# A change to a kernel

A Trainium2 kernel in raw Bass. Each change is traced through the code before it is run; then its result is given, and at the end why.

## The inputs

From the reference program:

~~~python
kernel_name = 'mk_cond_seq_d2_seqx_r4_09f540'
~~~

The reference program's inputs, by name, type and shape:

~~~text
x: float32 [16, 256, 512]
cond_2048: float32 [16, 512]
pos_BxS: int32 [16, 256]
L0_cond_W_ada: float32 [1024, 512]
L0_cond_b_ada: float32 [1024]
L0_cond_Wq: float32 [512, 512]
L0_cond_Wkd: float32 [128, 512]
L0_cond_Wku: float32 [128, 128]
L0_cond_Wvu: float32 [128, 128]
L0_cond_Wo: float32 [512, 512]
L1_cond_ln1_w: float32 [512]
L1_cond_ln1_tw: float32 [512, 512]
L1_cond_ln2_w: float32 [512]
L1_cond_ln2_tw: float32 [512, 512]
L1_cond_Wq: float32 [512, 512]
L1_cond_Wk: float32 [64, 512]
L1_cond_Wv: float32 [64, 512]
L1_cond_Wo: float32 [512, 512]
L1_cond_Wg: float32 [2048, 512]
L1_cond_Wu: float32 [2048, 512]
L1_cond_Wd: float32 [512, 2048]
~~~

## The kernel

This version passes the check below. Parts that the changes do not touch are left out, as marked.

~~~python
from contextlib import ExitStack
import numpy as np
import concourse.bass as bass
from concourse import mybir
ALU = mybir.AluOpType
ACT = mybir.ActivationFunctionType
AX = mybir.AxisListType
F32 = mybir.dt.float32
F16 = mybir.dt.float16
I32 = mybir.dt.int32
P = 128
SEQS, TOK, D = 16, 256, 512
TILES = TOK // P
CH = D // P
FF = 2048
FCH = FF // P
H0, KV0, HD0 = 16, 4, 32
H1, HD1 = 8, 64
LAT = 128
WINDOW, GLOBAL = 64, 64
LN_EPS, RMS_EPS = 1e-5, 1e-6
WS = 64.0
HS = 1.0 / 16.0
NEG = 1.0e30
K_OWN, K_NEAR = P, WINDOW + 1
K_TWO = K_OWN + K_NEAR
ROWS0 = 3 * HD0
TAB = 3 * HD1 // 2
ROUND = 1.5 * 2.0 ** 23
TWO_PI_1, TWO_PI_2 = 6.28125, 0.00193500518798828125
TWO_PI_3 = float(2 * np.pi - TWO_PI_1 - TWO_PI_2)
PI_IN = 3.1415925
PAIR = 2
NP = SEQS // PAIR
BOTH = range(PAIR)
PTOK = PAIR * TOK
DT = PAIR * TILES
UNIT = [
    [(s, 0, [(4 * g + j, j * P, P) for j in range(4)]) for g in range(4) for s in BOTH]
    + [(s, 1, [(2 * k + j, 2 * j * P, K_TWO) for j in range(2)]) for k in range(8) for s in BOTH],
    [(s, t, [(2 * k + j, j * TOK, TOK) for j in range(2)])
     for t in range(TILES) for k in range(4) for s in BOTH]]
UNITS = [len(units) for units in UNIT]
LAG = 2
FIRST_OF = [{(s, t): min(j for j, (s_, t_, _) in enumerate(units) if (s_, t_) == (s, t))
             for s in BOTH for t in range(TILES)} for units in UNIT]
LAST_OF = [{(s, t): max(j for j, (s_, t_, _) in enumerate(units) if (s_, t_) == (s, t))
            for s in BOTH for t in range(TILES)} for units in UNIT]
NORM_AT = [{LAST_OF[layer][s, 0] + LAG: s for s in BOTH} for layer in range(2)]
FILL_AT = [{LAST_OF[layer][s, 0] + LAG + 3: s for s in BOTH} for layer in range(2)]
def unit_uses(layer):
    uses = []
    for j in range(UNITS[layer]):
        uses.append((f"unit{layer}", j))
        if j in FILL_AT[layer]:
            uses.append((f"heads{layer}", FILL_AT[layer][j], 0))
    return uses + [(f"heads{layer}", s, 1) for s in BOTH]
T_ORDER = ([("fill0", s, b) for s in BOTH for b in range(2)] + [("keys0", s) for s in BOTH]
           + [("stack0", s, t, b) for t in range(TILES) for s in BOTH for b in range(2)]
           + unit_uses(0) + [("fill2", s, b) for s in BOTH for b in range(2)]
           + [("keys1", s) for s in BOTH]
           + [("stack1", s, t) for t in range(TILES) for s in BOTH]
           + unit_uses(1) + [("fill4", s, b) for s in BOTH for b in range(2)])
T_USE = {name: m for m, name in enumerate(T_ORDER)}
T_USES = len(T_ORDER)
HI_ORDER = [name for name in T_ORDER if name[0][:4] not in ("keys", "stac")]
HI_USE = {name: m for m, name in enumerate(HI_ORDER)}
HI_USES = len(HI_ORDER)
S_ORDER = ([(("lat", s), ("lat_low", 2, s + 1)) for s in BOTH]
           + [use for s in BOTH for use in ((("kv", s), ("rope_terms", 12, s + 1)),
                                            (("near", s), ("near_low", 2, s + 1)))]
           + [(("unit0", j), ("terms_made", sum(UNITS), j + 1)) for j in range(UNITS[0])]
           + [(("out0", s, t), ("mid_ready", 8, 2 * t + s + 1)) for t in range(TILES) for s in BOTH]
           + [(("kv1", s), ("rope_terms", 12, 6 + s + 1)) for s in BOTH]
           + [(("unit1", j), ("terms_made", sum(UNITS), UNITS[0] + j + 1))
              for j in range(UNITS[1])]
           + [(("out1", s, t), ("mid_ready", 8, 4 + 2 * t + s + 1))
              for t in range(TILES) for s in BOTH])
S_USE = {name: m for m, (name, _) in enumerate(S_ORDER)}
S_USES = len(S_ORDER)
PARTS = 4 * FCH + 8 * DT
def both(name, first, second):
    return [(f"{name}.0", first), (f"{name}.1", second)]
PLAN = (both("fill0", 0, 0) + both("lat", 3, 2) + both("query0", 0, 0) + both("kv", 1, 1)
        + both("keys", 3, 1) + both("query1", 1, 0) + both("stack0", 4, 1) + both("stack1", 3, 2)
        + [("scores0", 4)] + [(f"unit0_{j}", 1 + (j % 2)) for j in range(24)]
        + both("out0a", 0, 0) + both("heads0", 0, 0) + both("out0b", 2, 0)
        + both("fill2", 3, 1) + both("kv1", 2, 0) + both("query2", 1, 0)
        + both("keys1", 1, 1) + both("query3", 0, 0) + both("stack2", 2, 1) + both("stack3", 2, 1)
        + [("scores1", 3)] + [(f"unit1_{j}", j % 2) for j in range(16)]
        + both("out1a", 0, 0) + both("heads1", 0, 0) + both("out1b", 2, 0)
        + both("fill4", 3, 1))
PLAN.append(("end", PARTS - sum(parts for _, parts in PLAN)))
BEFORE = {name: sum(parts for _, parts in PLAN[:m + 1]) for m, (name, _) in enumerate(PLAN)}
PREVIOUS = dict(zip([name for name, _ in PLAN], [None] + [name for name, _ in PLAN]))
LN_STATS, LN_APPLY = {"unit1_3": 0, "unit1_5": 1}, {"unit1_7": 0, "unit1_9": 1}
PIECE = 512
PIECES_AT = {"first": range(0, 6), "query0.0": range(6, 10), "query1.0": range(10, 11),
             "unit0_1": range(11, 12), "unit0_4": range(12, 13), "unit0_7": range(13, 14),
             "unit0_8": range(14, 15), "unit0_15": range(15, 16), "unit0_17": range(16, 17),
             "unit0_20": range(17, 18), "unit0_23": range(18, 19)}
SLABS = [2, 3, 4, 5, 6, 7, 0, 1]
BIG = [f"slab{q}" for q in SLABS] + [f"wd{c}" for c in range(CH)]
HIGHS_AT = {"kv.0": ["slab2"], "keys.0": ["slab3"], "stack1.0": ["slab4"],
            "scores0": ["slab5"], "unit0_2": ["slab6"], "unit0_6": ["slab7"],
            "unit0_10": ["slab0"], "unit0_14": ["slab1"], "unit0_18": ["wd0"],
            "unit0_22": ["wd1"], "fill2.0": ["wd2"], "fill2.1": ["wd3"]}
LOWS_AT = {"unit0_0": BIG[1:10], "kv1.0": BIG[10:]}
CONDITION_AT, GAINS_AT, SINES_AT = {"query0.0": 2, "kv.0": 3}, "stack0.0", "kv.1"
def parts_at(step):
    return range(BEFORE.get(PREVIOUS[step], 0), BEFORE[step])
def chunks_at(step, done):
    return [f for f in range(FCH) if 4 * f + done - 1 in parts_at(step)]
def tiles_at(step):
    return [t for t in range(DT) if 4 * FCH + 8 * (t + 1) - 1 in parts_at(step)]
def count(n, per, k):
    i, off = n
    return off * per + k if i is None else i * per + (off * per + k)
def need(eng, sem, value):
    if isinstance(value, int) and value <= 0:
        return
    eng.wait_ge(sem, value)
def need_apart(eng, sem, value, met):
    if isinstance(value, int):
        need(eng, sem, value)
        return
    value = eng.to_reg(value)
    eng.wait_ge(*met)
    eng.wait_ge(sem, value)
def sequence(n, s):
    i, off = n
    return PAIR * off + s if i is None else i * PAIR + (PAIR * off + s)
def before(n, use, uses):
    return (n, use - 2) if use >= 2 else ((n[0], n[1] - 1), use - 2 + uses)
def build(nc, x, cond_t, pos_t, w_ada_t, b_ada_t, wq0_t, wkd_t, wku_t, wvu_t, wo0_t, ln1_w, tw1_t,
          ln2_w, tw2_t, wq1_t, wk1_t, wv1_t, wo1_t, wg_t, wu_t, wd_t, mask_c, rope0_c, freq_c,
          rope1, wgu, out):
    with ExitStack() as ctx:
        def sb(name, shape, dt=F32):
            return ctx.enter_context(nc.sbuf_tensor(name, shape, dt))
        def sem(name):
            return ctx.enter_context(nc.semaphore(name))
        def sems(name):
            return [sem(f"{name}{s}") for s in BOTH]
        def halves(name, shape):
            return tuple(sb(name + half, shape, F16) for half in ("_hi", "_lo"))
        def weight(name, chunks, cols):
            return halves(name, [P, chunks, cols])
# ... lines 149 to 156 left out
        RING = 4
# ... lines 158 to 164 left out
        mlp_t = (mlp[:, 0], mlp[:, 1])
        lat = [halves(f"lat{s}", [P, WINDOW + TOK]) for s in BOTH]
        stack = [sb(f"stack{s}", [P, 2048], F16) for s in BOTH]
        q_t = [sb(f"q_t{s}", [P, H0, TOK], F16) for s in BOTH]
# ... lines 169 to 174 left out
        SLOTS = LAG + 1
# ... lines 176 to 205 left out
        def bank(name):
            return ctx.enter_context(nc.psum_tensor(name, [P, 512], F32))
# ... lines 208 to 212 left out
        STAGES = 4
# ... lines 214 to 264 left out
        def wide(ap):
            return ap.rearrange("(c p) n -> p c n", p=P)
        raw = {"ada0": (2, [(wide(w_ada_t)[:, :, 0:D], CH, D, 0)]),
               "ada1": (3, [(wide(w_ada_t)[:, :, D:2 * D], CH, D, 0)]),
               "kv": (0, [(wide(wkd_t), CH, LAT, 0), (wku_t, 1, P, CH * LAT),
                          (wvu_t, 1, P, CH * LAT + P)]),
               "wq0": (1, [(wide(wq0_t), CH, D, 0)]),
# ... lines 272 to 277 left out
        for k, key in enumerate(BIG):
            at = int(key[-1])
            raw[key] = (1 + k % 3, [(wide(wd_t[at * D:(at + 1) * D, :]), CH, D, 0)]
                        if key[:2] == "wd" else
# ... lines 282 to 288 left out
        CONDITIONS = ["ada0", "ada1", "tw1", "tw2"]
        PIECE_OF = [("kv", wkd, 0, 0, 512), ("kv", wkv0, 0, 512, 256)] + [
# ... lines 291 to 293 left out
        def staged(key):
            return stage[:, raw[key][0], :]
        def split_wait(eng, key):
            if key in CONDITIONS:
                eng.wait_ge(cond_used, CONDITIONS.index(key) + 1)
            elif key in BIG:
                eng.wait_ge(big_split, BIG.index(key) + 1)
            else:
                eng.wait_ge(raw_split, max(m for m, p in enumerate(PIECE_OF) if p[0] == key) + 1)
        def flat(ap):
            return ap[:].rearrange("p c n -> p (c n)")
        def piece_views(piece, half):
            key, w, to, at, n = PIECE_OF[piece]
            slot = staged(key)
            if w is None:
                n = CH * HD1
                return [(slot[:, j * n:(j + 1) * n].rearrange("p (c k) -> p c k", c=CH),
                         wkv1[half][:, :, j * HD1:(j + 1) * HD1]) for j in range(2)]
            return [(slot[:, at:at + n], flat(w[half])[:, to:to + n])]
        early = [flat(half).rearrange("p (f m a c n) -> p f m a c n", f=RING, m=2, a=2, c=CH)
                 for half in wd]
        def chunk(f, staging=True):
            if staging and RING <= f < 3 * RING:
                return early[f // RING - 1][:, f % RING]
            return ring[:, f % RING]
        def big_views(key, half):
            slot, at = staged(key), int(key[-1])
            if key[:2] == "wd":
                return [(slot, flat(wd[half])[:, at * CH * D:(at + 1) * CH * D])]
            src = slot.rearrange("p (m c f k) -> p m f c k", m=2, c=CH, f=2)
            return [(src[:, m, f], chunk(2 * at + f)[:, m, half])
                    for f in range(2) for m in range(2)]
# ... lines 326 to 330 left out
        def _(sp):
            def load(key):
                slot, parts = raw[key]
                for k in older[key]:
                    split_wait(sp, k)
                for src, chunks, cols, at in parts:
                    dst = stage[:, slot, at:at + chunks * cols]
                    if chunks > 1:
                        dst = dst.rearrange("p (c n) -> p c n", c=chunks)
                    sp.dma_start(dst, src).then_inc(raw_in[slot], 16)
            def chunks_out(q):
                split_wait(sp, f"slab{q}")
                for f in (2 * q, 2 * q + 1):
                    done = ring_in[f] if f < RING else chunk_out[q]
                    sp.dma_start(wgu[f], chunk(f).rearrange("p m a c n -> p (m a c n)")).then_inc(
                        done, 16)
            def table_store(half):
                tiles = SEQS * TILES // 2
                sp.wait_ge(table_made, half + 1)
                sp.dma_start(rope1[half * tiles:(half + 1) * tiles].rearrange("t p n -> p t n"),
                             table[half].rearrange("p (t n) -> p t n", t=tiles)).then_inc(
                                 table_out, 16)
            def load_x(n, s):
                sp.dma_start(x_in[:, s], x_dram[sequence(n, s)]).then_inc(x_arrived[s], 16)
            def load_rope(n, s):
                sp.dma_start(rope1_sb[:, s], rope_tab[sequence(n, s)]).then_inc(
                    rope_arrived[s], 16)
# ... lines 358 to 364 left out
            load_x((None, 0), 1)
            load("kv")
            load("wq0")
            sp.dma_start(mask[:], mask_c).then_inc(const_in, 16)
# ... lines 369 to 388 left out
            def ring_loads(m, step, last):
                for f in chunks_at(step, 4):
                    g = (f + RING) % FCH
                    if last and g < RING:
                        continue
                    need_apart(sp, u_full, count(m, FCH, f + 1), (cond_used, 1))
                    sp.dma_start(ring[:, f % RING].rearrange("p m a c n -> p (m a c n)"),
                                 wgu[g]).then_inc(ring_in[f % RING], 16)
            def residual(n):
                for s in BOTH:
                    need(sp, mid_ready, count(n, 8, 4 + 2 + s + 1))
                    sp.dma_start(x_res[:, s], x_mid[:, s]).then_inc(res_copied[s], 16)
            def store(n, step):
                for t in tiles_at(step):
                    s, tile = divmod(t, TILES)
                    need_apart(sp, d_read, count(n, DT, DT + t + 1), (cond_used, 1))
                    sp.dma_start(out_dram[sequence(n, s)][:, tile, :],
                                 x_res[:, s, tile, :]).then_inc(out_stored, 16)
            def round_(n, m, last=False):
                residual(m)
                for step, _ in PLAN:
                    if step == "fill2.1":
                        for s in BOTH:
                            need_apart(sp, mid_ready, count(n, 8, 2 + s + 1), (cond_used, 1))
# ... lines 413 to 416 left out
                            load_rope((n[0], n[1] + 1), s)
                    ring_loads(m, step, False)
                    store(m, step)
                need_apart(sp, out_stored, count(m, 16 * DT, 16 * DT), (cond_used, 1))
            for s in BOTH:
                need(sp, mid_ready, 2 + s + 1)
                load_x((None, 1), s)
            for s in BOTH:
                need(sp, rope_sum, 10 + s + 1)
                load_rope((None, 1), s)
            with sp.Fori(0, NP - 2) as i:
                round_((i, 1), (i, 0))
            round_((None, NP - 1), (None, NP - 2), last=True)
            residual((None, NP - 1))
            for step, _ in PLAN:
                ring_loads((None, NP - 1), step, True)
                store((None, NP - 1), step)
            sp.wait_ge(out_stored, NP * 16 * DT)
        @block.gpsimd
        def _(pool):
            pool.memset(ident[:], 0.0).then_inc(ident_zero, 1)
            pool.memset(minus_half[:], -0.5).then_inc(half_made, 1)
            pool.wait_ge(ident_zero, 1)
            pool.affine_select(out=ident[:], in_=ident[:], compare_op=ALU.not_equal, fill=1.0,
                               base=0, pattern=[[-1, P]], channel_multiplier=1).then_inc(
                                   ident_made, 1)
            pool.wait_ge(ident_made, 1)
            pool.tensor_copy(ident16[:], ident[:]).then_inc(ident_made, 1)
            pool.wait_ge(half_made, 1)
            def ln_root(n, s):
                need_apart(pool, ln_stat, count(n, 4, 2 * s + 2), (half_made, 1))
                pool.tensor_scalar(ln_shifted[:, s], moments[:, s, :, 1], LN_EPS, 1.0, ALU.add,
                                   ALU.mult).then_inc(ln_eps_added, 1)
                need(pool, ln_eps_added, count(n, 2, s + 1))
                pool.tensor_tensor(ln_rstd[:, s], ln_shifted[:, s], minus_half[:],
                                   ALU.pow).then_inc(ln_rstd_ready, 1)
            def root(n, layer, s):
                need_apart(pool, square_sum, count(n, 8, 4 * layer + 2 + s + 1), (half_made, 1))
                pool.tensor_scalar(shifted[:, s], squares[:, s], 1.0 / D, RMS_EPS, ALU.mult,
                                   ALU.add).then_inc(eps_added, 1)
                need(pool, eps_added, count(n, 4, 2 * layer + s + 1))
                pool.tensor_tensor(rstd[:, s], shifted[:, s], minus_half[:], ALU.pow).then_inc(
                    rstd_ready, 1)
            def inner_lows(n, chunks):
                for f in chunks:
                    need(pool, inner_high, count(n, FCH, f + 1))
                    pool.tensor_tensor(inner_t[:, 1, f, :], inner[:], inner_t[:, 0, f, :],
                                       ALU.subtract).then_inc(inner_low, 1)
            def layers(n, m):
                for step, _ in PLAN:
                    for layer, name in ((0, "fill2"), (1, "fill4")):
                        if step[:-2] == name:
                            root(n, layer, int(step[-1]))
                    if step in LN_STATS:
                        ln_root((n[0], n[1] + 1), LN_STATS[step])
                    if m is not None:
                        inner_lows(m, chunks_at(step, 4))
                    else:
                        for key in LOWS_AT.get(step, ()):
                            big_lows(key)
            def big_lows(key):
                k = BIG.index(key)
                pool.wait_ge(big_high, k + 1)
                pool.tensor_scalar(staged(key), staged(key), WS, None, ALU.mult).then_inc(
                    big_scaled, 1)
                pool.wait_ge(big_scaled, k + 1)
                if key[:2] == "wd":
                    for q in (4, 5):
                        pool.wait_ge(chunk_out[q], 32)
                for (src, hi), (_, lo) in zip(big_views(key, 0), big_views(key, 1)):
                    ins = pool.tensor_tensor(lo, src, hi, ALU.subtract)
                ins.then_inc(big_split, 1)
            steps = [0]
            def step_(ins):
                steps[0] += 1
                ins.then_inc(angle_step, 1)
                pool.wait_ge(angle_step, steps[0])
            pool.memset(prob[:], 0.0).then_inc(prob_clear, 1)
            tiles = SEQS * TILES // 2
            pool.wait_ge(pos_in, 32)
            step_(pool.tensor_copy(posf, pos))
            for half in range(2):
                step_(pool.tensor_tensor(
                    angle.rearrange("p (t f) -> p t f", t=tiles),
                    posf[:, half * tiles:(half + 1) * tiles].unsqueeze(2).broadcast_to(
                        [P, tiles, HD1 // 2]),
                    freq.unsqueeze(1).broadcast_to([P, tiles, HD1 // 2]), ALU.mult))
                for c in range(2):
                    r_c = reduced[half][:, c * 512:(c + 1) * 512]
                    if half == 0:
                        ln_root((None, 0), c)
                    step_(pool.tensor_scalar(turns, angle, 1.0 / (2 * np.pi), 0.25 * (1 - c),
                                             ALU.mult, ALU.add))
                    step_(pool.tensor_scalar(turns, turns, ROUND, None, ALU.add))
                    step_(pool.tensor_scalar(turns, turns, -ROUND, None, ALU.add))
                    for period, rest in ((TWO_PI_1, angle), (TWO_PI_2, r_c), (TWO_PI_3, r_c)):
                        step_(pool.tensor_scalar(whole, turns, -period, None, ALU.mult))
                        step_(pool.tensor_tensor(r_c, whole, rest, ALU.add))
                    if c == 0:
                        step_(pool.tensor_scalar(r_c, r_c, float(np.pi / 2), None, ALU.add))
                pool.tensor_scalar(reduced[half], reduced[half], PI_IN, -PI_IN, ALU.min,
                                   ALU.max).then_inc(angle_ready, 1)
            big_lows("slab2")
# ... lines 520 to 533 left out
        def _(act):
# ... lines 535 to 551 left out
            def heads(n, layer, s, t):
                use = T_USE[f"heads{layer}", s, t]
                need(act, t_full, count(n, T_USES, use + 1))
                act.activation(act_t[s][0][:, :, t * P:(t + 1) * P],
                               trans[use % 2][:].rearrange("p (c q) -> p c q", c=CH),
                               ACT.Copy).then_inc(hi_done, 1)
# ... lines 558 to 570 left out
            def prob_highs(n, layer, j):
                use = T_USE[f"unit{layer}", j]
                need(act, t_full, count(n, T_USES, use + 1))
                freed = layer * UNITS[0] + (j - SLOTS + 1 if j >= SLOTS else 0)
                need(act, pv_done, count(n, sum(UNITS), freed))
                act.activation(prob_t[0][:, j % SLOTS, :], trans[use % 2][:], ACT.Copy).then_inc(
                    hi_done, 1)
            def layers(n, m):
                def ahead(step):
                    if m is not None:
                        tanhs(m, chunks_at(step, 2))
                    else:
                        weight_highs(step)
                        if step == SINES_AT:
                            for half in range(2):
                                act.wait_ge(angle_ready, half + 1)
                                act.activation(reduced[half], reduced[half], ACT.Sin).then_inc(
                                    sines, 1)
                        if step == "fill2.0":
                            act.wait_ge(gains_made, 4 * CH)
                        if step == "fill4.0":
                            act.wait_ge(table_out, 32)
                def behind(step):
                    if m is not None:
                        inner_highs(m, chunks_at(step, 4))
                def idle(*steps):
                    for step in steps:
                        ahead(step)
                        behind(step)
# ... lines 600 to 612 left out
                def stack_highs(k, used, dst, src, again=None, scale=1.0):
                    for s in BOTH:
                        need(act, rope_sum, count(n, 12, 2 * k + s + 1))
                        if used is not None:
                            need(act, t_full, count(n, T_USES, used[s] + 1))
                        act.activation(dst[s], src[s], ACT.Copy, scale=scale).then_inc(
                            stack_high, 1)
                    if again is not None:
                        for s in BOTH:
                            need(act, stack_high, count(n, 12, 2 * k + s + 1))
                            act.activation(again[s], dst[s], ACT.Copy).then_inc(stack_again, 1)
                def from_stack(use, copies):
                    need(act, t_full, count(n, T_USES, use + 1))
                    for to, at in copies:
                        ins = act.activation(to, at, ACT.Copy)
                    ins.then_inc(t_free, 1)
                def each(ap, size, d):
                    return [ap[:, s, 0, 0:size].rearrange("p (h d) -> p h d", d=d) for s in BOTH]
                for s in BOTH:
                    ahead(f"fill0.{s}")
                    fill(n, 0, s)
                    behind(f"fill0.{s}")
                for s in BOTH:
                    ahead(f"lat.{s}")
                    use = S_USE["lat", s]
                    need(act, s_full, count(n, S_USES, use + 1))
                    src = score[use % 2]
                    act.activation(lat[s][0][:, WINDOW:], src[:, 0:TOK], ACT.Copy, scale=1.0 / WS)
                    act.activation(lat[s][0][:, 0:WINDOW], src[:, P - WINDOW:P], ACT.Copy,
                                   scale=1.0 / WS).then_inc(lat_high, 1)
                    behind(f"lat.{s}")
                idle("query0.0", "query0.1")
                for s in BOTH:
                    ahead(f"kv.{s}")
                    use = S_USE["kv", s]
                    need(act, s_full, count(n, S_USES, use + 1))
                    kv = score[use % 2][:].rearrange("p (t n) -> p t n", t=TILES)
                    act.activation(v0[s][0][:, 0:TILES, :], kv[:, :, P:2 * P], ACT.Copy,
                                   scale=1.0 / WS).then_inc(v_high, 1)
                    use = S_USE["near", s]
                    need(act, s_full, count(n, S_USES, use + 1))
                    act.activation(v0[s][0][0:K_NEAR, 2, :], score[use % 2][0:K_NEAR, 0:P],
                                   ACT.Copy, scale=1.0 / WS).then_inc(v_high, 1)
                    behind(f"kv.{s}")
                stack_highs(0, None, [k[:, :, 0, :] for k in k_stack0], each(work, 2 * P, HD0),
                            [k[:, :, 2, :] for k in k_stack0])
                idle("keys.0", "keys.1")
                for s in BOTH:
                    use = T_USE["keys0", s]
                    keys = trans[use % 2][0:ROWS0].bitcast(F16).rearrange(
                        "p (t g k) -> p t g k", t=TILES, g=KV0)
                    from_stack(use, [(k0_t[s][:, :, 0:P], keys[:, 1]),
                                     (k0_t[s][:, :, P:P + WINDOW], keys[:, 0, :, P - WINDOW:P]),
                                     (k0_t[s][:, :, P + WINDOW:], keys[:, 0])])
                idle("query1.0", "query1.1")
                for t in range(TILES):
                    stack_highs(1 + t, [T_USE["keys0", s] if t == 0 else T_USE["stack0", s, 0, 1]
                                        for s in BOTH],
                                [q[:, :, 0, :] for q in q_stack0], each(work, D, HD0),
                                [q[:, :, 1, :] for q in q_stack0])
                    idle(f"stack{t}.0", f"stack{t}.1")
                    for s in BOTH:
                        for b in range(2):
                            use = T_USE["stack0", s, t, b]
                            from_stack(use, [(q_t[s][0:ROWS0, 8 * b:8 * b + 8, t * P:(t + 1) * P],
                                              trans[use % 2][0:ROWS0].bitcast(F16).rearrange(
# ... lines 679 to 681 left out
                for s in BOTH:
                    ahead(f"fill2.{s}")
                    fill(n, 2, s)
                    behind(f"fill2.{s}")
                for s in BOTH:
                    ahead(f"kv1.{s}")
                    use = S_USE["kv1", s]
                    need(act, s_full, count(n, S_USES, use + 1))
                    kv = score[use % 2][:, 0:TILES * P].rearrange("p (t n) -> p t n", t=TILES)
                    act.activation(v1[s][0], kv[:, :, HD1:P], ACT.Copy, scale=1.0 / WS).then_inc(
                        v_high, 1)
                    behind(f"kv1.{s}")
                stack_highs(3, None, [k[:, :, 0, :] for k in k_stack1], each(work, P, HD1),
                            [k[:, :, 1, :] for k in k_stack1])
                idle("query2.0", "query2.1", "keys1.0", "keys1.1")
                for s in BOTH:
                    use = T_USE["keys1", s]
                    from_stack(use, [(k1_t[s].rearrange("p a (t k) -> p a t k", t=TILES),
                                      trans[use % 2][:].bitcast(F16)[:, 0:4 * P].rearrange(
                                          "p (t a k) -> p a t k", t=TILES, a=2))])
                idle("query3.0", "query3.1")
                for t in range(TILES):
                    stack_highs(4 + t, [T_USE["keys1", s] for s in BOTH] if t else None,
                                [q[t][:, :, 0, :] for q in q_stack1], each(work, D, HD1),
                                scale=-float(HD1) ** -0.5)
                    idle(f"stack{2 + t}.0", f"stack{2 + t}.1")
                    for s in BOTH:
                        use = T_USE["stack1", s, t]
                        from_stack(use, [(q_t[s][:, 0:H1, t * P:(t + 1) * P],
                                          trans[use % 2][:].bitcast(F16).rearrange(
# ... lines 712 to 714 left out
                for s in BOTH:
                    ahead(f"fill4.{s}")
                    fill(n, 4, s)
                    behind(f"fill4.{s}")
                idle("end")
            def finish(n, layer, idle):
                idle(f"out{layer}a.0", f"out{layer}a.1")
                for s in BOTH:
                    square(n, layer, s, 0)
                idle(f"heads{layer}.0", f"heads{layer}.1")
                for s in BOTH:
                    heads(n, layer, s, 1)
                idle(f"out{layer}b.0", f"out{layer}b.1")
                for s in BOTH:
                    square(n, layer, s, 1)
            def square(n, layer, s, t):
                need(act, mid_ready, count(n, 8, 4 * layer + 2 * t + s + 1))
                act.activation(work[:, s, t, :], x_mid[:, s, t, :], ACT.Square,
                               accum_out=squares[:, s, t:t + 1]).then_inc(square_sum, 1)
            def weight_highs(step):
# ... lines 735 to 739 left out
                for key in HIGHS_AT.get(step, ()):
                    act.wait_ge(*landed[key])
                    if key in ("slab0", "slab1"):
                        act.wait_ge(chunk_out[6 + int(key[-1])], 32)
                    elif key[:2] == "wd":
                        for q in (2, 3):
# ... lines 746 to 749 left out
            def tanhs(n, chunks):
                for f in chunks:
                    need(act, g_full, count(n, FCH, f + 1))
                    if f > 0:
                        need(act, inner_ready, count(n, FCH, f))
                    act.activation(silu[:], gbank[:], ACT.Tanh, scale=0.5 / WS).then_inc(
                        tanh_done, 1)
            def inner_highs(n, chunks):
                for f in chunks:
                    need(act, inner_ready, count(n, FCH, f + 1))
                    act.activation(inner_t[:, 0, f, :], inner[:], ACT.Copy).then_inc(inner_high, 1)
# ... lines 761 to 770 left out
        def _(dve):
# ... lines 772 to 791 left out
            def heads_low(n, layer, s, t):
                use = T_USE[f"heads{layer}", s, t]
                need(dve, hi_done, count(n, HI_USES, HI_USE[f"heads{layer}", s, t] + 1))
                cols = slice(t * P, (t + 1) * P)
                dve.tensor_tensor(act_t[s][1][:, :, cols],
                                  trans[use % 2][:].rearrange("p (c q) -> p c q", c=CH),
                                  act_t[s][0][:, :, cols], ALU.subtract).then_inc(t_free, 1)
# ... lines 799 to 812 left out
            def prob_lows(n, layer, j):
                name = (f"unit{layer}", j)
                need(dve, hi_done, count(n, HI_USES, HI_USE[name] + 1))
                dve.tensor_tensor(prob_t[1][:, j % SLOTS, :], trans[T_USE[name] % 2][:],
                                  prob_t[0][:, j % SLOTS, :], ALU.subtract).then_inc(t_free, 1)
# ... lines 818 to 852 left out
            def normalise(n, layer, s, t):
                sums_, hd, heads = (sums0, HD0, H0) if layer == 0 else (sums1, HD1, H1)
                need(dve, pv_done, count(n, sum(UNITS),
                                         layer * UNITS[0] + LAST_OF[layer][s, t] + 1))
                dve.reciprocal(inv[:, s, t, 0:heads], sums_[:, s, t, :]).then_inc(inv_ready, 1)
                need(dve, inv_ready, count(n, 8, 4 * layer + 2 * t + s + 1))
                dve.tensor_tensor(
                    work[:, s, t, :].rearrange("p (h d) -> p h d", d=hd),
                    ybank[s][:].rearrange("p (h d) -> p h d", d=hd),
                    inv[:, s, t, 0:heads].unsqueeze(2).broadcast_to([P, heads, hd]),
                    ALU.mult).then_inc(weighted, 1)
            def add(n, layer, s, t):
                if layer == 0 and t == 0:
                    need(dve, res_copied[s], count((n[0], n[1] - 1), 16, 16))
                use = S_USE[f"out{layer}", s, t]
                need(dve, s_full, count(n, S_USES, use + 1))
                src = x_in if layer == 0 else x_mid
                dve.scalar_tensor_tensor(x_mid[:, s, t, :], score[use % 2][:], 1.0 / WS,
                                         src[:, s, t, :], ALU.mult, ALU.add).then_inc(mid_ready, 1)
            def rotate0(ps, q_or_k, t, heads, dst, swap, done):
                view = ps.rearrange("p (h two d) -> p h two d", two=2, d=HD0 // 2)
                for c, (src, to) in enumerate(((view, dst), (view[:, :, ::-1, :], swap))):
                    table = rope0[:, q_or_k, t, c, :].rearrange("p (two d) -> p two d", two=2)
                    ins = dve.tensor_tensor(
                        to.rearrange("p (h two d) -> p h two d", two=2, d=HD0 // 2), src,
                        table.unsqueeze(1).broadcast_to([P, heads, 2, HD0 // 2]), ALU.mult)
                if done is not None:
                    ins.then_inc(done, 1)
# ... lines 881 to 893 left out
            def rope_adds(n, k, size):
                for s in BOTH:
                    need(dve, rope_terms, count(n, 12, 2 * k + s + 1))
                    dve.tensor_tensor(work[:, s, 0, 0:size], work[:, s, 0, 0:size],
                                      work[:, s, 1, 0:size], ALU.add).then_inc(rope_sum, 1)
            def ln_stats(n, s):
                need(dve, x_arrived[s], count(n, 16, 16))
                for t in range(TILES):
                    dve.bn_stats(bn[:, s, t, :], x_in[:, s, t, :]).then_inc(bn_raw, 1)
                for t in range(TILES):
                    need_apart(dve, bn_raw, count(n, 4, 2 * s + t + 1), (const_in, 32))
                    dve.bn_aggr(moments[:, s, t, :], bn[:, s, t, :]).then_inc(ln_stat, 1)
            def ln_apply(n, s):
                need(dve, ln_rstd_ready, count(n, 2, s + 1))
                for t in range(TILES):
                    dve.tensor_scalar(normed[s][:, t, :], x_in[:, s, t, :], moments[:, s, t, 0:1],
                                      ln_rstd[:, s, t:t + 1], ALU.subtract, ALU.mult).then_inc(
                                          ln_ready, 1)
            def rotated(s, size):
                return work[:, s, 0, 0:size], work[:, s, 1, 0:size]
            def layer0(n, m):
                for s in BOTH:
                    between(m, f"fill0.{s}")
                    halves_low(n, 0, s)
                for s in BOTH:
                    between(m, f"lat.{s}")
                    need(dve, lat_high, count(n, 2, s + 1))
                    src = score[S_USE["lat", s] % 2]
                    hi, lo = lat[s]
                    dve.scalar_tensor_tensor(lo[:, WINDOW:], src[:, 0:TOK], 1.0 / WS,
                                             hi[:, WINDOW:], ALU.mult, ALU.subtract)
                    dve.scalar_tensor_tensor(lo[:, 0:WINDOW], src[:, P - WINDOW:P], 1.0 / WS,
                                             hi[:, 0:WINDOW], ALU.mult,
                                             ALU.subtract).then_inc(lat_low, 1)
                between(m, "query0.0", "query0.1")
                for s in BOTH:
                    between(m, f"kv.{s}")
                    need(dve, v_high, count(n, 6, 2 * s + 1))
                    kv = score[S_USE["kv", s] % 2][:].rearrange("p (t n) -> p t n", t=TILES)
                    hi, lo = v0[s]
                    dve.scalar_tensor_tensor(lo[:, 0:TILES, :], kv[:, :, P:2 * P], 1.0 / WS,
                                             hi[:, 0:TILES, :], ALU.mult, ALU.subtract)
                    for t in range(TILES):
                        rotate0(kv[:, t, 0:P], 1, t, KV0, work[:, s, 0, t * P:(t + 1) * P],
                                work[:, s, 1, t * P:(t + 1) * P], None if t == 0 else rope_terms)
                    need(dve, v_high, count(n, 6, 2 * s + 2))
# ... lines 940 to 944 left out
                for s in BOTH:
                    need(dve, stack_high, count(n, 12, s + 1))
                    dve.tensor_tensor(k_stack0[s][:, :, 1, :], work[:, s, 0, 0:2 * P].rearrange(
                        "p (g d) -> p g d", d=HD0), k_stack0[s][:, :, 0, :],
                                      ALU.subtract).then_inc(stack_low, 1)
                between(m, "keys.0", "keys.1", "query1.0", "query1.1")
                for t in range(TILES):
                    for s in BOTH:
# ... lines 953 to 981 left out
            def layer1(n, m):
                for s in BOTH:
                    between(m, f"fill2.{s}")
                    halves_low(n, 2, s)
                for s in BOTH:
                    between(m, f"kv1.{s}")
                    need(dve, v_high, count(n, 6, 4 + s + 1))
                    kv = score[S_USE["kv1", s] % 2][:, 0:TILES * P].rearrange(
                        "p (t n) -> p t n", t=TILES)
                    dve.scalar_tensor_tensor(v1[s][1], kv[:, :, HD1:P], 1.0 / WS, v1[s][0],
                                             ALU.mult, ALU.subtract)
                    need(dve, rope_arrived[s], count(n, 16, 16))
                    for t in range(TILES):
                        rotate1(kv[:, t, 0:HD1], s, t, 1, work[:, s, 0, t * HD1:(t + 1) * HD1],
                                work[:, s, 1, t * HD1:(t + 1) * HD1],
                                None if t == 0 else rope_terms)
                rope_adds(n, 3, P)
                for s in BOTH:
# ... lines 1000 to 1005 left out
                    ins.then_inc(stack_low, 1)
                between(m, "query2.0", "query2.1", "keys1.0", "keys1.1", "query3.0", "query3.1")
                for t in range(TILES):
                    for s in BOTH:
# ... lines 1010 to 1023 left out
                for s in BOTH:
                    between(m, f"fill4.{s}")
                    halves_low(n, 4, s)
                between(m, "end")
# ... lines 1028 to 1047 left out
            def weight_lows(step):
                for piece in PIECES_AT.get(step, ()):
                    dve.wait_ge(raw_high, piece + 1)
                    for (src, hi), (_, lo) in zip(piece_views(piece, 0), piece_views(piece, 1)):
                        ins = dve.scalar_tensor_tensor(lo, src, WS, hi, ALU.mult, ALU.subtract)
                    ins.then_inc(raw_split, 1)
            def gates(n, chunks):
                for f in chunks:
                    need(dve, tanh_done, count(n, FCH, f + 1))
                    dve.scalar_tensor_tensor(silu[:], silu[:], 1.0, gbank[:], ALU.add,
                                             ALU.mult).then_inc(gated, 1)
            def inners(n, chunks):
                for f in chunks:
                    need(dve, u_full, count(n, FCH, f + 1))
                    need(dve, gated, count(n, FCH, f + 1))
                    if f > 0:
                        need(dve, inner_high, count(n, FCH, f))
                        need(dve, inner_low, count(n, FCH, f))
                    dve.scalar_tensor_tensor(inner[:], ubank[:], 0.5 * HS / (WS * WS), silu[:],
                                             ALU.mult, ALU.mult).then_inc(inner_ready, 1)
            def sums(n, tiles):
                for t in tiles:
                    s, tile = divmod(t, TILES)
                    need(dve, res_copied[s], count(n, 16, 16))
                    need(dve, d_full, count(n, DT, t + 1))
                    dve.scalar_tensor_tensor(x_res[:, s, tile, :], (gbank, ubank)[t % 2][:],
                                             1.0 / (WS * HS), x_res[:, s, tile, :], ALU.mult,
                                             ALU.add).then_inc(d_read, 1)
# ... lines 1076 to 1093 left out
        def _(pe):
            def product(out_ap, left, right, start=True, stop=True):
                pe.matmul(out_ap, left[0], right[0], start=start, stop=False)
                pe.matmul(out_ap, left[0], right[1], start=False, stop=False)
                return pe.matmul(out_ap, left[1], right[0], start=False, stop=stop)
            def cut(pair, *at):
                return pair[0][at], pair[1][at]
            events = {"lat_low": lat_low, "rope_terms": rope_terms, "near_low": near_low,
                      "terms_made": terms_made, "mid_ready": mid_ready}
            def score_bank(n, name):
                use = S_USE[name]
                m, last = before(n, use, S_USES)
                key, per, k = S_ORDER[last][1]
                need(pe, events[key], count(m, per, k))
                return score[use % 2]
            def trans_bank(n, name):
                use = T_USE[name]
                m, last = before(n, use, T_USES)
                need(pe, t_free, count(m, T_USES, last + 1))
                return trans[use % 2]
# ... lines 1114 to 1126 left out
            def heads(n, layer, s, t):
                bank_ = trans_bank(n, (f"heads{layer}", s, t))
                need(pe, weighted, count(n, 8, 4 * layer + 2 * t + s + 1))
                for c in range(CH):
                    ins = pe.transpose(bank_[:, c * P:(c + 1) * P],
                                       work[:, s, t, c * P:(c + 1) * P], ident[:])
                ins.then_inc(t_full, 1)
            def token_major(out_ap, src, t, w, cols):
                for c in range(CH):
                    ins = product(out_ap, cut(src, slice(None), c, slice(t * P, (t + 1) * P)),
                                  cut(w, slice(None), c, slice(0, cols)), c == 0, c == CH - 1)
                return ins
            def queries(n, layer, s, t, w):
                if t == 1:
                    need(pe, rope_terms, count(n, 12, 2 * (1 + 3 * layer) + s + 1))
                elif layer == 0:
                    need(pe, weighted, count((n[0], n[1] - 1), 8, 6 + s + 1))
                else:
                    need(pe, weighted, count(n, 8, 2 + s + 1))
                token_major(ybank[s][:], act_t[s], t, w, D).then_inc(y_full, 1)
            def stacks(n, name, s, k, again, rows, at, heads):
                bank_ = trans_bank(n, name)[0:rows].bitcast(F16)
                need(pe, stack_low, count(n, 12, 2 * k + s + 1))
                if again is not None:
                    need(pe, stack_again, count(n, 8, 2 * again + s + 1))
                for m in range(heads):
                    ins = pe.transpose(bank_[:, m * P:(m + 1) * P],
                                       stack[s][:, at + m * rows:at + (m + 1) * rows], ident16[:])
                ins.then_inc(t_full, 1)
            def placed(layer, s, t):
                name = ("stack0", s, t, 1) if layer == 0 else ("stack1", s, t)
                return T_USE[name] + 1
            def unit_scores(n, layer, j):
# ... lines 1160 to 1176 left out
            def unit_transposes(n, layer, j):
                need(pe, terms_made, count(n, sum(UNITS), layer * UNITS[0] + j + 1))
                bank_ = trans_bank(n, (f"unit{layer}", j))
                for b in range(4):
                    ins = pe.transpose(bank_[:, b * P:(b + 1) * P],
                                       prob[:, j % SLOTS, b * P:(b + 1) * P], ident[:])
                ins.then_inc(t_full, 1)
# ... lines 1184 to 1226 left out
            def finish(n, m, layer, w):
                for s in BOTH:
                    between(m, f"out{layer}a.{s}")
                    project(n, layer, s, 0, w)
                for s in BOTH:
                    between(m, f"heads{layer}.{s}")
                    heads(n, layer, s, 1)
                for s in BOTH:
                    between(m, f"out{layer}b.{s}")
                    project(n, layer, s, 1, w)
            def project(n, layer, s, t, w):
                bank_ = score_bank(n, (f"out{layer}", s, t))
                need(pe, t_free, count(n, T_USES, T_USE[f"heads{layer}", s, t] + 1))
                token_major(bank_[:], act_t[s], t, w, D).then_inc(s_full, 1)
            def layer0(n, m):
                for s in BOTH:
                    between(m, f"fill0.{s}")
                    fill(n, 0, s)
                for s in BOTH:
                    between(m, f"lat.{s}")
                    bank_ = score_bank(n, ("lat", s))
                    for c in range(CH):
                        if c % 2 == 0:
                            need(pe, t_free, count(n, T_USES, T_USE["fill0", s, c // 2] + 1))
                        ins = product(bank_[:, 0:TOK], cut(wkd, slice(None), c, slice(None)),
                                      cut(act_t[s], slice(None), c, slice(None)), c == 0,
                                      c == CH - 1)
                    ins.then_inc(s_full, 1)
                for s in BOTH:
                    between(m, f"query0.{s}")
                    queries(n, 0, s, 0, wq0)
                for s in BOTH:
                    between(m, f"kv.{s}")
                    need(pe, lat_low, count(n, 2, s + 1))
                    bank_ = score_bank(n, ("kv", s))
                    for t in range(TILES):
                        ins = product(bank_[:, t * TOK:(t + 1) * TOK],
                                      cut(lat[s], slice(None),
                                          slice(WINDOW + t * P, WINDOW + t * P + P)),
                                      cut(wkv0, slice(None), 0, slice(None)))
                    ins.then_inc(s_full, 1)
                    bank_ = score_bank(n, ("near", s))
                    product(bank_[0:K_NEAR, 0:P], cut(lat[s], slice(None), slice(0, K_NEAR)),
                            cut(wkv0, slice(None), 0, slice(P, 2 * P))).then_inc(s_full, 1)
                for s in BOTH:
                    between(m, f"keys.{s}")
                    stacks(n, ("keys0", s), s, 0, 0, ROWS0, 0, TILES * KV0)
                for s in BOTH:
                    between(m, f"query1.{s}")
                    queries(n, 0, s, 1, wq0)
                for t in range(TILES):
                    for s in BOTH:
                        between(m, f"stack{t}.{s}")
                        for b in range(2):
                            stacks(n, ("stack0", s, t, b), s, 1 + t, 1 + t, ROWS0, 8 * b * ROWS0, 8)
                units(n, m, 0)
                finish(n, m, 0, wo0)
            def layer1(n, m):
                for s in BOTH:
                    between(m, f"fill2.{s}")
                    fill(n, 2, s)
                for s in BOTH:
                    between(m, f"kv1.{s}")
                    need(pe, t_free, count(n, T_USES, T_USE["fill2", s, 1] + 1))
                    bank_ = score_bank(n, ("kv1", s))
                    for t in range(TILES):
# ... lines 1293 to 1297 left out
                for s in BOTH:
                    between(m, f"keys1.{s}")
                    stacks(n, ("keys1", s), s, 3, 3, P, 0, 2 * TILES)
                for s in BOTH:
                    between(m, f"query3.{s}")
                    queries(n, 1, s, 1, wq1)
                for t, at in enumerate(Q1_AT):
                    for s in BOTH:
                        between(m, f"stack{2 + t}.{s}")
                        stacks(n, ("stack1", s, t), s, 4 + t, None, P, at, H1)
                units(n, m, 1)
                finish(n, m, 1, wo1)
                for s in BOTH:
                    between(m, f"fill4.{s}")
                    fill(n, 4, s)
                between(m, "end")
# ... lines 1314 to 1353 left out
            WEIGHTS_FOR = {"lat.0": ["kv"], "query0.0": ["wq0"],
                           "out0a.0": ["wo0"], "kv1.0": ["wkv1"], "query2.0": ["wq1"],
                           "out1a.0": ["wo1"], "end": ["wd3"]}
            def between(m, step):
                if m is not None:
                    for part in parts_at(step):
                        mlp_part(m, part)
                    return
                if step in CONDITION_AT:
                    conditioning(CONDITION_AT[step])
                for key in WEIGHTS_FOR.get(step, ()):
                    split_wait(pe, key)
            def conditioning(k):
                pe.wait_ge(*landed[CONDITIONS[k]])
                slot = staged(CONDITIONS[k]).rearrange("p (c n) -> p c n", c=CH)
                for j in range(CH):
                    for c in range(CH):
                        ins = pe.matmul(mod[:, k * CH + j, :], slot[:, c, j * P:(j + 1) * P],
                                        cond[:, c, :], start=c == 0, stop=c == CH - 1)
                ins.then_inc(cond_used, 1)
# ... lines 1374 to 1384 left out
def key_mask():
    q = np.arange(P)[:, None]
    own = np.arange(P)[None, :]
    own_ok = (np.abs(q - own) <= WINDOW) | (own % GLOBAL == 0)
    near = np.arange(P - WINDOW, P)[None, :]
    near_ok = (q + P - near <= WINDOW) | (near % GLOBAL == 0)
    ok = np.concatenate([own_ok, near_ok, np.ones((P, 1), bool)], axis=1)
    return np.where(ok, 0.0, NEG).astype(np.float32)
def frequencies(width):
    f = np.float32(1.0) / np.float32(10000.0) ** (np.arange(0, width, 2, dtype=np.float32)
                                                  / np.float32(width))
    return f.astype(np.float32)
def rope_table0():
    angle = np.arange(TOK, dtype=np.float32)[:, None] * frequencies(HD0)[None, :]
    cos, sin = np.cos(angle.astype(np.float64)), np.sin(angle.astype(np.float64))
    one = np.stack([np.concatenate([cos, cos], 1), np.concatenate([-sin, sin], 1)], 1)
    both = np.stack([one * (-(HD0 ** -0.5) / WS), one / WS])
    both = both.reshape(2, TILES, P, 2, HD0).transpose(2, 0, 1, 3, 4)
    return np.ascontiguousarray(both.reshape(P, -1).astype(np.float32))
def kernel(**inputs):
    import concourse.bacc as bacc
    from concourse.bass_utils import run_bass_kernel_spmd
    def get(name):
        return np.asarray(inputs[name])
    def turned(name):
        return np.ascontiguousarray(get(name).T)
    def by_feature(v):
        return np.ascontiguousarray(v.reshape(-1, P).T)
# ... lines 1413 to 1430 left out
    args = {name: nc.dram_tensor(name + "_dram", a.shape, mybir.dt.from_np(a.dtype),
                                 kind="ExternalInput").ap() for name, a in arrays.items()}
    args["rope1"] = nc.dram_tensor("rope1_dram", (SEQS * TILES, P, TAB), F32, kind="Internal").ap()
    args["wgu"] = nc.dram_tensor("wgu_dram", (FCH, P, 4 * D), F16, kind="Internal").ap()
    args["out"] = nc.dram_tensor("out_dram", (SEQS, TOK, D), F32, kind="ExternalOutput").ap()
# ... lines 1436 to 1440 left out
~~~

## The check

Each version is built for the chip and then run in the instruction-level simulator with its race detector on. The run must end, and the outputs must be finite and agree with the reference within bounds. A version can fail by a data race, a semaphore race, a deadlock, NaN or inf, wrong values, a read of memory that it has not written, or a refusal by the build. The simulator fills memory that was never written with NaN and refuses most reads of bytes that still belong to an earlier tile.

## Change 1, to the kernel above

~~~diff
--- before.py
+++ after.py
@@ -81,13 +81,13 @@
 PARTS = 4 * FCH + 8 * DT
 def both(name, first, second):
     return [(f"{name}.0", first), (f"{name}.1", second)]
-PLAN = (both("fill0", 0, 0) + both("lat", 3, 2) + both("query0", 0, 0) + both("kv", 1, 1)
-        + both("keys", 3, 1) + both("query1", 1, 0) + both("stack0", 4, 1) + both("stack1", 3, 2)
-        + [("scores0", 4)] + [(f"unit0_{j}", 1 + (j % 2)) for j in range(24)]
+PLAN = (both("fill0", 0, 2) + both("lat", 3, 2) + both("query0", 0, 0) + both("kv", 1, 1)
+        + both("keys", 3, 1) + both("query1", 3, 0) + both("stack0", 4, 1) + both("stack1", 4, 2)
+        + [("scores0", 4), ("unit0_0", 2)] + [(f"unit0_{j}", 1) for j in range(1, 24)]
         + both("out0a", 0, 0) + both("heads0", 0, 0) + both("out0b", 2, 0)
         + both("fill2", 3, 1) + both("kv1", 2, 0) + both("query2", 1, 0)
-        + both("keys1", 1, 1) + both("query3", 0, 0) + both("stack2", 2, 1) + both("stack3", 2, 1)
-        + [("scores1", 3)] + [(f"unit1_{j}", j % 2) for j in range(16)]
+        + both("keys1", 2, 1) + both("query3", 0, 0) + both("stack2", 3, 1) + both("stack3", 3, 1)
+        + [("scores1", 4)] + [(f"unit1_{j}", j % 2) for j in range(16)]
         + both("out1a", 0, 0) + both("heads1", 0, 0) + both("out1b", 2, 0)
         + both("fill4", 3, 1))
 PLAN.append(("end", PARTS - sum(parts for _, parts in PLAN)))
@@ -464,9 +464,9 @@
                                        ALU.subtract).then_inc(inner_low, 1)
             def layers(n, m):
                 for step, _ in PLAN:
-                    for layer, name in ((0, "fill2"), (1, "fill4")):
-                        if step[:-2] == name:
-                            root(n, layer, int(step[-1]))
+                    if step in ("fill2.0", "fill4.0"):
+                        for s in BOTH:
+                            root(n, ("fill2.0", "fill4.0").index(step), s)
                     if step in LN_STATS:
                         ln_root((n[0], n[1] + 1), LN_STATS[step])
                     if m is not None:
~~~

### Trace

1. The diff, hunk by hunk.
- `PLAN`: MLP parts are redistributed. `fill0.1` goes 0→2, `query1.0` 1→3, `stack1.0` 3→4. `unit0_0` gets 2 parts and every other layer 0 unit gets 1. `keys1.0` goes 1→2, `stack2.0` and `stack3.0` 2→3, `scores1` 3→4, and `end` takes the remainder. Through `parts_at` this moves gbank/ubank matmuls, tanhs, gates, inners, ring loads, sums and stores. The semaphores are g_full, u_full, tanh_done, gated, inner_*, d_full, d_read, ring_in and out_stored.
- Pool `layers`: both `root` calls of a layer now run at `fill2.0` or `fill4.0`. They touch squares, shifted, rstd, eps_added and rstd_ready.

2. Totals. PARTS = 4·16 + 8·4 = 96. The old plan reaches 62 after the units and 96 after `fill4.1`, so `end` was 0. New running sums: fill0 2, lat 7, kv 9, keys 13, query1 16, stack0 21, stack1 27, scores0 31, unit0_0 33, units 56, out0b 58, fill2 62, kv1 64, query2 65, keys1 68, stack2 72, stack3 76, scores1 80, unit1 88, out1b 90, fill4 94. `end` is 2, not negative. All 96 parts occur once.

3. Event positions. A gate ends at 4f+1 and an inner at 4f+3.
- fill0.1: 0-1 (g0). lat.0: 2-4 (i0). lat.1: 5-6 (g1). kv.0: 7 (i1). keys.0: 9-11 (g2,i2). query1.0: 13-15 (g3,i3). stack0.0: 16-19 (g4,i4).
- stack1.0: 21-24 (g5,i5). stack1.1: 25-26 (g6). scores0: 27-30 (i6,g7). unit0_0: 31-32 (i7). unit0_j: part 32+j, up to 55 (i13).
- out0b.0: 56-57 (g14). fill2.0: 58-60 (i14). fill2.1: 61 (g15). kv1.0: 62-63 (i15).
- Down tiles end at 71 (stack2.1), 79 (scores1), 87 (unit1_15) and 95 (end).

4. Can a step mixing a gate and an inner hang DVE? Tanh f+1 needs inner_ready f, and inner f needs gated f, so the order inside `between` matters, and those DVE lines are left out. The old plan had both mixes: keys.0 with parts 7-9 (i1,g2) and stack0.0 with 12-15 (g3,i3). The new mixes are the same two kinds. No step finishes two inners, which would need `inner_high` from a later `behind`.

5. Part 0 now runs at fill0.1, before `fill(n, 0, 1)`. Does it read mlp_t before fill4's low halves exist? PE first runs `fill(n, 0, 0)`, uses 0 and 1 in T_ORDER. `trans_bank` calls `before(n, use, T_USES)`, so those uses wait for t_free of uses T_USES-2 and T_USES-1, the last two fill4 entries. All four fill4 entries are freed by then. At fill0.0 this printed wait would not come first, and fill0.0 still has 0 parts. The body of `mlp_part` is left out, yet this printed wait covers the operand.

6. Is gbank free for part 0? `sums` puts tile 2 in gbank and tile 3 in ubank. Tile 2's sum runs at unit1_15, before DVE's fill4 low halves, which step 5's waits cover. Tile 3's sum is at `end`. The up parts 2-3 are at lat.0, after PE uses 2 and 3, which wait for t_free of uses 0 and 1. DVE frees those after `between(m, "end")`. The new distance is covered on both banks.

7. g0 at fill0.1: ACT runs `ahead("fill0.1")` after `fill(n,0,0)`, DVE runs `between` after `halves_low(n,0,0)`, and PE computes parts 0-1 after its transposes for s=0. No engine needs a later s=1 item. No cycle.

8. query1.0 (g3,i3): could PE's `queries` for t=1 block? It waits rope_terms 3 or 4, produced after DVE's `between(... "query1.0", "query1.1")`. PE does parts 13-15 before that wait, and query1.1 has 0 parts. DVE can therefore finish both. ACT reaches tanh 3 after `from_stack` for keys0, whose t_full came from PE's keys steps. inner_high 2 was issued in ACT's `idle("keys.0", ...)`. No cycle.

9. out0b.0 now carries g14 where it carried i15. ACT reaches it after `square` t=0 and `heads` t=1, which need DVE's t=0 adds and t=1 normalise. DVE's `finish` is left out, so its exact order is unseen. PE's own order (project t=0, heads t=1, then out0b) already requires `weighted`, and nothing printed makes ACT, up to and including its out0b.0, depend on DVE work after out0b.

10. fill2.0 now holds i14. Is the root move sound? `root` waits square_sum 4·layer+2+s+1, i.e. 3 and 4 for layer 0. ACT issues those squares in t,s order within `finish`, before its fill2.0. What they need from Pool is at most inner_low 13, issued at unit0_23. Both roots can thus complete before Pool's `inner_lows` for chunk 14. The s=0 then s=1 order keeps eps_added and rstd_ready counts valid, and `.index(step)` gives layers 0 and 1. With `m` None, LOWS_AT has no key at fill2.0 or fill2.1, so big_lows keeps its order.

11. i15 at kv1.0, first down part 64 at query2.0. ACT's inner_high 15 is in `behind("kv1.0")`, after s_full of kv1.0, which PE signals before query2.0. Pool's inner_low 15 follows its roots. Neither needs anything PE does at query2.0.

12. SP: the chunk 14 ring load at fill2.0 precedes the mid_ready wait at fill2.1. Chunk 15's follows at kv1.0 and loads g=3 for the next round. Chunks 14 and 15 use slots reloaded after chunks 10 and 11. Part of `round_` at load_rope is left out. `parts_at("end")` contains 95, so the store happens before `need_apart(sp, out_stored, ...)`, and x_res is not recopied early. PE, DVE and ACT each handle `end` in printed lines.

13. Tile 0 now finishes at stack2.1. PE computes part 71 after `stacks` for s=0, needing stack_low for t=0. If DVE summed before those lows, it would hang. DVE's layer 1 lines there are left out. ACT does `stack_highs` first, then `idle`, and in layer 0 the old plan already had a gate at stack1.1 behind the same kind of `stacks`. The matching DVE order fits, but it is unproved for layer 1.

14. inner_t WAR: inner_highs of the next chunk 0 wait inner_ready, which follows u_full, which PE signals after part 95. The Trainium skill's TensorE page states matmuls complete in program order. mlp_t's last read (part 63) also precedes fill4's t_full.

15. Weighing: no certain fault appears. The riskiest new access is part 0's read of mlp_t at fill0.1, closed by `need(pe, t_free, count(m, T_USES, last + 1))` for uses 0 and 1. The residual risk is a deadlock from unseen DVE order at stack2.1 or out0b.0. The forecast is a pass.

Verdict before the run: it passes the check (chance of passing: 84 in 100).

### Result

The version passed the check.

## Why change 1 passed

A near version deadlocked:

~~~text
DeadlockException: Deadlock detected!
simulate(): machine quiescent with 9 timeline(s) still parked — deadlock:
  Core 0: DVE waits for PL, PL waits for ACT, ACT waits for DVE.
  The program has branches, so an instruction said to be still to come may never run.
  Core 0: DVE is stuck at I-3569 (TensorScalarPtr, kernel.py:980): rstd_ready (Sem148) is 5 and must be >= 6. PL I-725 (TensorTensor, kernel.py:458) adds 1 on each pass of its loop, and PL is stuck in that loop at I-729; 3 more instructions would add to it.
[cut]
~~~

From that version to this one:

~~~diff
--- before.py
+++ after.py
@@ -465,7 +465,7 @@
             def layers(n, m):
                 for step, _ in PLAN:
-                    for layer, name in ((0, "fill2"), (1, "fill4")):
-                        if step[:-2] == name:
-                            root(n, layer, int(step[-1]))
+                    if step in ("fill2.0", "fill4.0"):
+                        for s in BOTH:
+                            root(n, ("fill2.0", "fill4.0").index(step), s)
                     if step in LN_STATS:
                         ln_root((n[0], n[1] + 1), LN_STATS[step])
~~~

The weak point is `fill2.0`. The new `PLAN` gives it parts 58 to 60, and 59 = 4·14 + 3, so `inner_lows` for chunk 14 falls there on Pool. The old plan held parts 64 to 66 there, all down parts, and that protected the per-sequence `root`.

In the near version Pool ran `root` for s = 0, then `need(pool, inner_high, ...)` for chunk 14, and only at `fill2.1` `root` for s = 1. The message has DVE needing `rstd_ready` 6 and finding 5. `root` adds 4 per pass, so 6 is pass 1, layer 0, s = 1. DVE waits for Pool's second root, Pool waits for ACT, and ACT waits for DVE. Likely Pool's stuck I-729 is the chunk 14 low, ACT wants `inner_ready` for chunk 14, and DVE issues that only after using both rstd values. The message names the ring, but the DVE lines between are left out.

Here `for s in BOTH:` under `if step in ("fill2.0", "fill4.0")` issues both roots before `inner_lows(m, chunks_at(step, 4))`. Their inputs, `square_sum` 3 and 4, come from squares that ACT issues before `fill2.0`. The rule comes from the code and message: a queue blocked on a wait cannot reach a later instruction that its partner needs. The `fill4` half changes nothing about chunks, since `fill4.0` has none.

On a chip. No chip run of this version is shown, and a pass in the simulator leaves that open.

The trace in hindsight. The forecast was right. Step 10 decided it: both roots can complete before Pool's `inner_lows` for chunk 14. It did not state that the old placement would deadlock.

Step 2's sums hold on a recount: the old plan reaches 96 after `fill4.1`, so `end` was 0, and the new sums end in 94 and 2.

Steps 4, 9 and 13 rested on DVE lines left out. The pass settles their doubts for the simulated runs: the mixed gate and inner order, `out0b.0`, and the tile 0 sum at `stack2.1` did not hang.

To carry over. When a schedule table moves chunk work onto a step where the same in-order queue also produces per-sequence values, check that every value the partner engine needs before serving that chunk is issued ahead of the chunk's wait.
